# A change to a kernel

A Trainium2 kernel in raw Bass. Each change is traced through the code before it is run; then its result is given, and at the end why.

## The inputs

From the reference program:

~~~python
kernel_name = 'mk_decoder_postln_d4_seqx_r8_4b12df'
~~~

The reference program's inputs, by name, type and shape:

~~~text
x: float32 [32, 128, 128]
ctx_768: float32 [32, 128, 96]
mask_BxS_bf1: bool [32, 128]
mask_BxS2_bf1: bool [32, 128]
L0_attn_Wq: float32 [128, 128]
L0_attn_bq: float32 [128]
L0_attn_Wk: float32 [128, 128]
L0_attn_bk: float32 [128]
L0_attn_Wv: float32 [128, 128]
L0_attn_bv: float32 [128]
L0_attn_Wp: float32 [128, 128]
L0_attn_bp: float32 [128]
L0_attn_bias_table: float32 [249, 16]
L0_attn_temperature: float32 [1]
L0_xattn_Wq: float32 [128, 128]
L0_xattn_Wk: float32 [96, 128]
L0_xattn_Wv: float32 [96, 128]
L0_xattn_W_film_in: float32 [128, 256]
L0_xattn_b_film_in: float32 [256]
L0_xattn_W_film_out: float32 [128, 256]
L0_xattn_b_film_out: float32 [256]
L0_xattn_g_norm_in: float32 [128]
L0_xattn_b_norm_in: float32 [128]
L0_xattn_g_norm_out: float32 [128]
L0_xattn_b_norm_out: float32 [128]
L0_xattn_g_ffn: float32 [128]
L0_xattn_b_ffn: float32 [128]
L0_xattn_W1: float32 [128, 512]
L0_xattn_b1: float32 [512]
L0_xattn_W2: float32 [512, 128]
L0_xattn_b2: float32 [128]
L0_xattn_log_dt: float32 [128]
L0_xattn_A_re: float32 [128, 64]
L0_xattn_A_im: float32 [128, 64]
L0_xattn_C_re: float32 [128, 64]
L0_xattn_C_im: float32 [128, 64]
L0_xattn_D_skip: float32 [128]
L0_xattn_mod_gate: float32 []
L0_ffn_slot_init: float32 [64, 128]
L0_ffn_slot_scale: float32 [64, 1]
L0_ffn_w1: float32 [64, 256]
L0_ffn_b1: float32 [64]
L0_ffn_w2: float32 [64, 64]
L0_ffn_b2: float32 [64]
L0_ffn_gru_wih: float32 [384, 128]
L0_ffn_gru_whh: float32 [384, 128]
L0_ffn_gru_bih: float32 [384]
L0_ffn_gru_bhh: float32 [384]
L0_ffn_wv: float32 [128, 128]
L0_ffn_bv: float32 [128]
L0_ffn_wo: float32 [128, 128]
L0_ffn_bo: float32 [128]
L0_ffn_tau: float32 [1]
L1_attn_Wq: float32 [128, 128]
L1_attn_bq: float32 [128]
L1_attn_Wk: float32 [128, 128]
L1_attn_bk: float32 [128]
L1_attn_Wv: float32 [128, 128]
L1_attn_bv: float32 [128]
L1_attn_Wo: float32 [128, 128]
L1_attn_bo: float32 [128]
L1_xattn_Wq: float32 [128, 512]
L1_xattn_Wk: float32 [96, 512]
L1_xattn_Wv: float32 [96, 512]
L1_xattn_Wout: float32 [512, 128]
L1_xattn_bout: float32 [128]
L1_ffn_ln1_w: float32 [128]
L1_ffn_ln2_w: float32 [128]
L1_ffn_Wq: float32 [128, 128]
L1_ffn_Wk: float32 [128, 32]
L1_ffn_Wv: float32 [128, 32]
L1_ffn_Wo: float32 [128, 128]
L1_ffn_Wr: float32 [128, 8]
L1_ffn_Wg: float32 [8, 128, 256]
L1_ffn_Wu: float32 [8, 128, 256]
L1_ffn_Wd: float32 [8, 256, 128]
L2_attn_Wq: float32 [128, 128]
L2_attn_bq: float32 [128]
L2_attn_Wk: float32 [128, 128]
L2_attn_bk: float32 [128]
L2_attn_Wv: float32 [128, 128]
L2_attn_bv: float32 [128]
L2_attn_Wo: float32 [128, 128]
L2_attn_bo: float32 [128]
L2_xattn_Wq: float32 [128, 128]
L2_xattn_bq: float32 [128]
L2_xattn_Wk: float32 [96, 128]
L2_xattn_bk: float32 [128]
L2_xattn_Wv: float32 [96, 128]
L2_xattn_bv: float32 [128]
L2_xattn_W1: float32 [128, 256]
L2_xattn_b1: float32 [256]
L2_xattn_W2: float32 [256, 128]
L2_xattn_b2: float32 [128]
L2_ffn_We: float32 [8, 128, 128]
L2_ffn_be: float32 [8, 128]
L2_ffn_Wg: float32 [8, 128]
L2_ffn_bg: float32 [8]
L3_attn_W_qkv: float32 [128, 3072]
L3_attn_W_out: float32 [1024, 128]
L3_xattn_Wq: float32 [128, 128]
L3_xattn_bq: float32 [128]
L3_xattn_Wk: float32 [96, 128]
L3_xattn_bk: float32 [128]
L3_xattn_Wv: float32 [96, 128]
L3_xattn_bv: float32 [128]
L3_xattn_Wo: float32 [128, 128]
L3_xattn_bo: float32 [128]
L3_ffn_gate_w: float32 [8, 128]
L3_ffn_gate_b: float32 [8]
L3_ffn_expert_w: float32 [8, 128, 128]
L3_ffn_expert_b: float32 [8, 128]
~~~

## The kernel

This version passes the check below. Parts that the changes do not touch are left out, as marked.

~~~python
from contextlib import ExitStack
import numpy as np
import concourse.bass as bass
from concourse import mybir
ALU = mybir.AluOpType
ACT = mybir.ActivationFunctionType
AX = mybir.AxisListType
F32 = mybir.dt.float32
BF16 = mybir.dt.bfloat16
U8 = mybir.dt.uint8
U32 = mybir.dt.uint32
I32 = mybir.dt.int32
P = 128
# ... lines 14 to 16 left out
STEPS = NB // 2
D64 = 64
# ... lines 19 to 29 left out
        self.sem, self.base, self.per = sem, base, per
    def at(self, step, n):
        return step * self.per + (self.base + n)
class Signals:
    def __init__(self, nc):
        self.nc, self.last, self.of = nc, {}, (0, "")
# ... lines 36 to 39 left out
        self.last, self.of = {}, (self.of[0] + 1, name)
# ... lines 41 to 46 left out
        self.last[name] = (c, steps)
# ... lines 48 to 50 left out
    def ring(self, name, n, per, steps=STEPS):
# ... lines 52 to 61 left out
def host_pack(I):
    A = []
# ... lines 64 to 212 left out
class Kernel:
# ... lines 214 to 218 left out
        self.X = self.sb("X", [P, NB, DM], F32)
# ... lines 220 to 231 left out
        self.bank = [ctx.enter_context(nc.psum_tensor(f"bank{i}", [P, 512], F32)) for i in range(8)]
# ... lines 233 to 244 left out
    def sb(self, name, shape, dt):
        return self.ctx.enter_context(self.nc.sbuf_tensor(name, shape, dt))
# ... lines 247 to 258 left out
def load_stage(k):
    nc = k.nc
    with nc.Block() as block:
        @block.sync
        def _(sp):
            k.load_weights(sp, "const")
            k.load_weights(sp, STAGES[0])
            sp.dma_start(k.X[:], k.x.rearrange("b t d -> t b d")).then_inc(k.x_loaded, 16)
# ... lines 267 to 290 left out
def store_stage(k):
    with k.nc.Block() as block:
        @block.sync
        def _(sp):
            sp.dma_start(k.out.rearrange("b t d -> t b d"), k.X[:]).then_inc(k.stored, 16)
# ... lines 296 to 302 left out
class Tail:
    def __init__(self, k, ctx, name, steps=STEPS):
# ... lines 305 to 307 left out
        self.st = ctx.enter_context(k.nc.sbuf_tensor(name + "st", [P, 2, 6], F32))
        self.mv = ctx.enter_context(k.nc.sbuf_tensor(name + "mv", [P, 2, 2], F32))
        self.rs = ctx.enter_context(k.nc.sbuf_tensor(name + "rstd", [P, 2, 2], F32))
        self.summed = sig.pair("summed", 1, steps)
# ... lines 312 to 316 left out
    def stats(self, dve, t, s):
        nc = self.nc
        dve.wait_ge(self.summed[s].sem, self.summed[s].at(t, 1))
# ... lines 320 to 323 left out
    def rstd(self, pool, t, s):
        nc = self.nc
        pool.wait_ge(self.moments[s].sem, self.moments[s].at(t, 1))
        nc.gpsimd.tensor_tensor(self.rs[:, s, 0:1], self.mv[:, s, 1:2], self.k.eps[:, 0:1],
                                ALU.add).then_inc(self.var_eps[s].sem, 1)
        pool.wait_ge(self.var_eps[s].sem, self.var_eps[s].at(t, 1))
        nc.gpsimd.tensor_tensor(self.rs[:, s, 1:2], self.rs[:, s, 0:1], self.k.neg_half[:, 0:1],
                                ALU.pow).then_inc(self.rstd_sb[s].sem, 1)
    def apply(self, dve, t, s):
        nc = self.nc
        dve.wait_ge(self.rstd_sb[s].sem, self.rstd_sb[s].at(t, 1))
        nc.vector.tensor_scalar(self.k.X[:, 2 * t + s, :], self.r[:, s, :], self.mv[:, s, 0:1],
                                self.rs[:, s, 1:2], ALU.subtract, ALU.mult).then_inc(self.written[s].sem, 1)
def attention8(k, stage, name, cross=False, bias=False, mlp=False, grouped=None, scale=D8 ** -0.5):
    k.sig.new_stage(name)
    nc, sig = k.nc, k.sig
    with ExitStack() as ctx:
        def sb(what, shape, dt=F32):
            return ctx.enter_context(nc.sbuf_tensor(f"{name}_{what}", shape, dt))
        xs = sb("xs", [P, 2, DM])
# ... lines 344 to 365 left out
        v1 = sb("v1", [P, 2, H16, D8 + 1])
        nm = sb("nm", [P, 2, H16], BF16)
        nmT = sb("nmT", [P, 2, P], BF16)
        pT = sb("pT", [P, 2, H16, P])
        rs = sb("rs", [P, 2, H16])
        o = sb("o", [P, 2, DM])
        oT = sb("oT", [P, 2, P])
        xb = sb("xb", [P, 2, DM])
        tail = Tail(k, ctx, name)
# ... lines 375 to 377 left out
        A, B, C, O = k.bank[0], k.bank[1], k.bank[2], k.bank[3]
        ring = k.bank[4:8]
# ... lines 380 to 399 left out
        p_sb = sig.pair("p_sb", 4)
        o_ps = sig.pair("o_ps")
        o_sb = sig.pair("o_sb")
# ... lines 403 to 405 left out
        xb_sb = sig.pair("xb_sb")
        rs_sb = sig.pair("rs_sb")
        const = sig.one("stage_const", 4, 1)
        with nc.Block() as block:
# ... lines 410 to 413 left out
            def _(pool):
                def stage_in(t):
                    for s in range(2):
                        pool.wait_ge(xT_ps[s].sem, xT_ps[s].at(t, 0))
                        if grouped is not None:
                            pool.wait_ge(xn_sb[s].sem, xn_sb[s].at(t, 0))
                        else:
                            pool.wait_ge(xb_sb[s].sem, xb_sb[s].at(t, 0))
                        if cross:
                            pool.wait_ge(v_ps[s].sem, v_ps[s].at(t, 0))
                            nc.gpsimd.tensor_copy(cs[:, s, :], k.ctxT[:, 2 * t + s, :])
                        nc.gpsimd.tensor_copy(xs[:, s, :], k.X[:, 2 * t + s, :]).then_inc(staged[s].sem, 1)
                def spread_queries(t):
# ... lines 427 to 429 left out
                    for s in range(2):
                        if grouped is not None:
                            pool.wait_ge(turned_sb[s].sem, turned_sb[s].at(t, 1))
                            pool.wait_ge(p_sb[s].sem, p_sb[s].at(t, 0))
# ... lines 434 to 437 left out
                        pool.wait_ge(p_sb[s].sem, p_sb[s].at(t, 0))
# ... lines 439 to 442 left out
                def residual(t):
                    for s in range(2):
                        if grouped is None:
                            pool.wait_ge(r_sb[s].sem, r_sb[s].at(t, 0))
                            pool.wait_ge(staged[s].sem, staged[s].at(t, 1))
                            nc.gpsimd.tensor_tensor(xb[:, s, :], xs[:, s, :], k.w(name + "bo"),
                                                    ALU.add).then_inc(xb_sb[s].sem, 1)
# ... lines 450 to 454 left out
                nc.gpsimd.memset(v1[:], 1.0).then_inc(const.sem, 1)
# ... lines 456 to 468 left out
            def _(act):
# ... lines 470 to 475 left out
                def projected(t):
                    for s in range(2):
                        act.wait_ge(xT_ps[s].sem, xT_ps[s].at(t, 1))
                        nc.scalar.activation(xT[:, s, :], A[:, 0:P], ACT.Copy).then_inc(xT_sb[s].sem, 1)
# ... lines 480 to 488 left out
                def exponentials(t):
                    for s in range(2):
# ... lines 491 to 493 left out
                        for j in range(4):
# ... lines 495 to 497 left out
                            nc.scalar.activation(
                                pT[:, s, 4 * j:4 * j + 4, :].rearrange("p h q -> p (h q)"), ring[j][:], ACT.Exp,
                                scale=sc[:, 1:2] if bias else scale).then_inc(p_sb[s].sem, 1)
                def outputs(t):
                    for s in range(2):
                        act.wait_ge(oT_ps[s].sem, oT_ps[s].at(t, 1))
                        nc.scalar.activation(oT[:, s, :], A[:, 0:P], ACT.Copy).then_inc(oT_sb[s].sem, 1)
# ... lines 505 to 524 left out
            def _(dve):
# ... lines 526 to 549 left out
                def values(t):
                    dve.wait_ge(v_ps[1].sem, v_ps[1].at(t, 1))
                    for s in range(2):
# ... lines 553 to 555 left out
                        if grouped is not None:
                            nc.vector.tensor_copy(v1[:, s, :, 0:D8], v).then_inc(v_sb[s].sem, 1)
# ... lines 558 to 561 left out
                def maxima(t):
                    for s in range(2):
                        for j in range(4):
# ... lines 565 to 567 left out
                            nc.vector.tensor_reduce(
                                nm[:, s, 4 * j:4 * j + 4], ring[j][:].rearrange("p (h q) -> p h q", q=P),
                                AX.X, ALU.max, negate=True).then_inc(max_read[j].sem, 1)
                def normalised(t):
                    for s in range(2):
                        dve.wait_ge(o_ps[s].sem, o_ps[s].at(t, 1))
                        ov = O[:, 0:H16 * (D8 + 1)].rearrange("p (h d) -> p h d", d=D8 + 1)
                        nc.vector.reciprocal(rs[:, s, :], ov[:, :, D8]).then_inc(rs_sb[s].sem, 1)
                        dve.wait_ge(rs_sb[s].sem, rs_sb[s].at(t, 1))
                        dve.wait_ge(oT_ps[s].sem, oT_ps[s].at(t, 0))
                        nc.vector.tensor_tensor(
                            o[:, s, :].rearrange("p (h d) -> p h d", d=D8), ov[:, :, 0:D8],
                            rs[:, s, :].unsqueeze(2).to_broadcast([P, H16, D8]), ALU.mult).then_inc(o_sb[s].sem, 1)
                def summed(t):
                    for s in range(2):
                        dve.wait_ge(y_ps[s].sem, y_ps[s].at(t, 1))
                        dve.wait_ge(x_out[s].sem, x_out[s].at(t, 0))
                        if grouped is None:
                            dve.wait_ge(xb_sb[s].sem, xb_sb[s].at(t, 1))
# ... lines 587 to 599 left out
                if bias:
# ... lines 601 to 606 left out
                    nc.vector.reciprocal(sc[:, 1:2], sc[:, 2:3]).then_inc(const.sem, 1)
# ... lines 608 to 619 left out
            def _(pe):
                def project(t, before):
                    for s in range(2):
# ... lines 623 to 627 left out
                        nc.tensor.transpose(A[:, 0:P], src_x[:, s, :], ident).then_inc(xT_ps[s].sem, 1)
# ... lines 629 to 647 left out
                def score(t):
                    for s in range(2):
                        pe.wait_ge(km16_sb[s].sem, km16_sb[s].at(t, 1))
                        for j in range(4):
                            if s == 0:
                                pe.wait_ge(p_sb[1].sem, p_sb[1].at(t, 0))
# ... lines 654 to 664 left out
                    for s in range(2):
# ... lines 666 to 675 left out
                        for j in range(4):
                            if s == 0:
                                pe.wait_ge(max_read[j].sem, max_read[j].at(t, 2))
                            else:
                                pe.wait_ge(p_sb[0].sem, p_sb[0].at(t, j + 1))
# ... lines 681 to 693 left out
                def weigh(t):
                    for s in range(2):
                        pe.wait_ge(p_sb[s].sem, p_sb[s].at(t, 4))
                        pe.wait_ge(v_sb[s].sem, v_sb[s].at(t, 1))
                        if s == 0:
                            pe.wait_ge(o_sb[1].sem, o_sb[1].at(t, 0))
                        else:
                            pe.wait_ge(o_sb[0].sem, o_sb[0].at(t, 1))
                        for h in range(H16):
                            last = nc.tensor.matmul(O[:, h * (D8 + 1):(h + 1) * (D8 + 1)], pT[:, s, h, :],
                                                    v1[:, s, h, :], start=True, stop=True)
                        last.then_inc(o_ps[s].sem, 1)
                def project_out(t, after):
                    for s in range(2):
                        pe.wait_ge(o_sb[s].sem, o_sb[s].at(t, 1))
                        if s == 1:
                            pe.wait_ge(oT_sb[0].sem, oT_sb[0].at(t, 1))
                        elif after is not None:
# ... lines 712 to 714 left out
                        nc.tensor.transpose(A[:, 0:P], o[:, s, :], ident).then_inc(oT_ps[s].sem, 1)
# ... lines 716 to 718 left out
                        elif s == 1:
# ... lines 720 to 726 left out
                        elif after is not None:
                            pe.wait_ge(k_sb[1].sem, k_sb[1].at(after, 1))
                        for c in range(2):
                            last = nc.tensor.matmul(B[:, P * c:P * c + P], k.w(name + "W1")[:, P * c:P * c + P],
# ... lines 731 to 751 left out
def attention64(k, stage, name, heads, cross=False, rope=False, scale=D64 ** -0.5):
# ... lines 753 to 755 left out
    UN = heads // 4
    VN = heads * D64 // 512
    W1 = D64 + 1
    QK = 2 * C2 if rope else C2
    ANY = QK + 2 * VN + 2
    with ExitStack() as ctx:
        def sb(what, shape, dt=F32):
            return ctx.enter_context(nc.sbuf_tensor(f"{name}_{what}", shape, dt))
        xs = sb("xs", [P, 2, DM])
        cs = sb("cs", [DC, 2, P])
        xT = sb("xT", [P, 2, P])
        qk = sb("qk", [P, 2, C2, 2, P])
        qk16 = sb("qk16", [P, 2, C2, 2, P], BF16) if rope else qk
        turned = sb("turned", [P, 2, 2, 2 * P]) if rope else None
        v1 = sb("v1", [P, 2, heads, W1])
# ... lines 771 to 782 stand in the diff
        staged = sig.pair("staged")
        xT_ps = sig.pair("xT_ps")
        xT_sb = sig.pair("xT_sb")
        proj_ps = sig.ring("proj_ps", 2, ANY // 2)
        proj_read = sig.ring("proj_read", 2, (ANY - 2 - (QK if rope else 0)) // 2)
        turned_sb = sig.one("turned_units", QK, STEPS)
        qk_sb = sig.one("qk_units", QK, STEPS)
        qk16_sb = sig.one("qk16_sb", 2, STEPS)
        filled = sig.ring("scores_in_bank", UN, 4)
        max_read = sig.ring("max_read", UN, 2)
# ... lines 793 to 795 left out
        p_sb = sig.pair("p_sb", UN)
        o_ps = sig.pair("o_units_ps", UN)
        rs_sb = sig.pair("rs_units", UN)
        o_sb = sig.pair("o_units", UN)
        oT_ps = sig.pair("oT_banks_ps", C2 // 4)
        oT_sb = sig.pair("oT_banks", C2 // 4)
        xb_sb = sig.pair("xb_sb")
        const = sig.one("stage_const", 1, 1)
        def unit_heads(j):
            return [8 * (j // 2) + 2 * i + j % 2 for i in range(4)]
        with nc.Block() as block:
            @block.sync
            def _(sp):
                k.load_weights(sp, k.next_stage(stage))
            @block.gpsimd
            def _(pool):
                nc.gpsimd.memset(nm[:], 0.0)
# ... lines 813 to 827 stand in the diff
                        pool.wait_ge(turned_sb.sem, turned_sb.at(t, u + 1))
                        nc.gpsimd.tensor_tensor(qk[:, u // C2, u % C2].rearrange("p s q -> p (s q)"),
                                                turned[:, u % 2, 0, :], turned[:, u % 2, 1, :],
                                                ALU.add).then_inc(qk_sb.sem, 1)
                    for s in range(2):
                        if not rope:
                            pool.wait_ge(tail.summed[s].sem, tail.summed[s].at(t, 0))
# ... lines 835 to 842 stand in the diff
                act.wait_ge(const.sem, const.base + 1)
                with act.Fori(0, STEPS) as t:
                    for s in range(2):
                        act.wait_ge(xT_ps[s].sem, xT_ps[s].at(t, 1))
                        nc.scalar.activation(xT[:, s, :], A[:, 0:P], ACT.Copy).then_inc(xT_sb[s].sem, 1)
                    for u in range(0 if rope else QK):
                        act.wait_ge(proj_ps[u % 2].sem, proj_ps[u % 2].at(t, u // 2 + 1))
                        nc.scalar.activation(qk[:, u // (C2 // 2), 2 * (u % (C2 // 2)):2 * (u % (C2 // 2)) + 2]
                                             .rearrange("p c s q -> p (c s q)"), proj[u % 2][:],
                                             ACT.Copy).then_inc(proj_read[u % 2].sem, 1)
                    for s in range(2):
                        act.wait_ge(o_ps[s].sem, o_ps[s].at(t, 0))
                        for i in range(VN):
                            u = QK + VN * s + i
                            act.wait_ge(proj_ps[u % 2].sem, proj_ps[u % 2].at(t, u // 2 + 1))
                            nc.scalar.activation(v1[:, s, 8 * i:8 * i + 8, 0:D64],
                                                 proj[u % 2][:].rearrange("p (h d) -> p h d", d=D64),
                                                 ACT.Copy).then_inc(proj_read[u % 2].sem, 1)
                    for s in range(2):
                        act.wait_ge(nmT_ps[s].sem, nmT_ps[s].at(t, 1))
                        nc.scalar.activation(nmT[:, s, :], A[:, 0:P // 2].bitcast(BF16),
                                             ACT.Copy).then_inc(nmT_sb[s].sem, 1)
                        for j in range(UN):
                            if j == 0 and s == 0:
                                act.wait_ge(o_ps[1].sem, o_ps[1].at(t, 0))
                            elif j == 0:
                                act.wait_ge(o_ps[0].sem, o_ps[0].at(t, UN))
                            act.wait_ge(filled[j].sem, filled[j].at(t, 3 + s))
                            nc.scalar.activation(pT[:, 4 * j:4 * j + 4, :].rearrange("p h q -> p (h q)"), ring[j][:],
                                                 ACT.Exp, scale=scale).then_inc(p_sb[s].sem, 1)
                        for i in range(C2 // 4):
                            act.wait_ge(oT_ps[s].sem, oT_ps[s].at(t, i + 1))
                            nc.scalar.activation(oT[:, 4 * i:4 * i + 4, :].rearrange("p c q -> p (c q)"), A[:],
                                                 ACT.Copy).then_inc(oT_sb[s].sem, 1)
            @block.vector
            def _(dve):
                dve.wait_ge(k.loaded[stage], 16)
                dve.wait_ge(const.sem, const.base + 1)
                with dve.Fori(0, STEPS) as t:
                    for u in range(QK if rope else 0):
# ... lines 883 to 887 left out
                        nc.vector.tensor_tensor(turned[:, u % 2].rearrange("p a q -> p (a q)"), proj[u % 2][:],
                                                k.w("rope64"), ALU.mult).then_inc(turned_sb.sem, 1)
                    for i in range(2 if rope else 0):
# ... lines 891 to 893 left out
                    for s in range(2):
                        for j in range(UN):
                            dve.wait_ge(filled[j].sem, filled[j].at(t, 1 + s))
                            if j == 0:
                                dve.wait_ge(nmT_ps[s].sem, nmT_ps[s].at(t, 0))
                            nc.vector.tensor_reduce(
                                nm[:, s, 4 * j:4 * j + 4], ring[j][:].rearrange("p (h q) -> p h q", q=P),
                                AX.X, ALU.max, negate=True).then_inc(max_read[j].sem, 1)
                        dve.wait_ge(max_read[UN - 1].sem, max_read[UN - 1].at(t, 1 + s))
                        nc.vector.tensor_copy(nm[:, s, D64:D64 + heads], nm[:, s, 0:heads]).then_inc(nm_sb[s].sem, 1)
# ... lines 904 to 911 stand in the diff
                            elif j == 0:
                                dve.wait_ge(oT_ps[0].sem, oT_ps[0].at(t, C2 // 4))
# ... lines 914 to 927 stand in the diff
            @block.tensor
            def _(pe):
                pe.wait_ge(k.loaded[stage], 16)
                if cross:
                    pe.wait_ge(k.ctx_loaded, 16)
                with pe.Fori(0, STEPS) as t:
                    def bank_free(u):
                        b = u % 2
                        n = u // 2
                        if n == 0:
                            pe.wait_ge(tail.summed[b].sem, tail.summed[b].at(t, 0))
                        elif rope and u - 2 < QK:
# ... lines 940 to 942 left out
                    def reads_before(u):
                        return len([v for v in range(u % 2, u, 2) if not (rope and v < QK)])
                    for s in range(2):
# ... lines 946 to 950 left out
                        nc.tensor.transpose(A[:, 0:P], xs[:, s, :], ident).then_inc(xT_ps[s].sem, 1)
# ... lines 952 to 955 left out
                    for u in range(QK):
                        bank_free(u)
                        if rope:
# ... lines 959 to 965 left out
                        for i, (w, c) in enumerate(parts):
                            last = nc.tensor.matmul(proj[u % 2][:, 256 * i:256 * i + 256], k.w(w)[:, P * c:P * c + P],
                                                    mov, start=True, stop=True)
                        last.then_inc(proj_ps[u % 2].sem, 1)
                    for s in range(2):
                        for i in range(VN):
                            u = QK + VN * s + i
                            bank_free(u)
                            nc.tensor.matmul(proj[u % 2][:], src[:, s, :], k.w(name + "Wv")[:, 512 * i:512 * i + 512],
                                             start=True, stop=True).then_inc(proj_ps[u % 2].sem, 1)
                    if rope:
                        pe.wait_ge(qk16_sb.sem, qk16_sb.at(t, 2))
                    else:
                        for b in range(2):
                            pe.wait_ge(proj_read[b].sem, proj_read[b].at(t, QK // 2))
# ... lines 981 to 987 stand in the diff
                                nc.tensor.matmul(ring[j][:], k.ident_bf[:], k.causal[:, 0].rearrange("p h q -> p (h q)"),
                                                 start=True, stop=False, skip_group_check=True)
                            for i, h in enumerate(unit_heads(j)):
                                b0 = D64 * (h % 2)
                                last = nc.tensor.matmul(ring[j][:, P * i:P * i + P], qk16[b0:b0 + D64, 0, h // 2, s, :],
                                                        qk16[b0:b0 + D64, 1, h // 2, s, :], start=not rope, stop=True,
                                                        skip_group_check=True)
                            last.then_inc(filled[j].sem, 1)
                    for s in range(2):
                        pe.wait_ge(nm_sb[s].sem, nm_sb[s].at(t, 1))
                        if s == 0:
                            pe.wait_ge(xT_sb[1].sem, xT_sb[1].at(t, 1))
                        else:
                            pe.wait_ge(oT_sb[0].sem, oT_sb[0].at(t, C2 // 4))
                        nc.tensor.transpose(A[:, 0:P // 2].bitcast(BF16), nm[:, s, :],
                                            k.ident_bf[:]).then_inc(nmT_ps[s].sem, 1)
                        pe.wait_ge(nmT_sb[s].sem, nmT_sb[s].at(t, 1))
                        for j in range(UN):
# ... lines 1006 to 1012 stand in the diff
                            for i, h in enumerate(unit_heads(j)):
                                b0 = D64 * (h % 2)
                                dst = ring[j][:, P * i:P * i + P]
                                nc.tensor.matmul(dst, qk[b0:b0 + D64, 1, h // 2, s, :], qk[b0:b0 + D64, 0, h // 2, s, :],
                                                 start=not rope, stop=False, skip_group_check=True)
                                last = nc.tensor.matmul(dst, k.head_row[b0:b0 + D64, 4 * j + i, :],
                                                        nmT[b0:b0 + D64, s, :], start=False, stop=True,
                                                        skip_group_check=True)
                            last.then_inc(filled[j].sem, 1)
                        if s == 0:
                            for b in range(2):
# ... lines 1024 to 1037 stand in the diff
                        for i in range(C2 // 4):
                            if i >= 1:
                                pe.wait_ge(oT_sb[s].sem, oT_sb[s].at(t, i))
                            for c in range(4):
                                last = nc.tensor.transpose(A[:, P * c:P * c + P],
                                                           o[:, 8 * i + 2 * c:8 * i + 2 * c + 2, :]
                                                           .rearrange("p h d -> p (h d)"), ident)
                            last.then_inc(oT_ps[s].sem, 1)
                        pe.wait_ge(oT_sb[s].sem, oT_sb[s].at(t, C2 // 4))
                        u = QK + 2 * VN + s
                        for c in range(C2):
                            last = nc.tensor.matmul(proj[u % 2][:, 0:P], oT[:, c, :],
# ... lines 1050 to 1052 left out
def attention_relu(k, stage, name):
    k.sig.new_stage(name)
    nc, sig = k.nc, k.sig
    with ExitStack() as ctx:
        def sb(what, shape, dt=F32):
            return ctx.enter_context(nc.sbuf_tensor(f"{name}_{what}", shape, dt))
        xs = sb("xs", [P, 2, DM])
        xb = sb("xb", [P, 2, DM])
# ... lines 1061 to 1066 left out
        tail = Tail(k, ctx, name)
        bank = lambda s, i: k.bank[4 * s + i]
# ... lines 1069 to 1074 left out
        y_ps, xb_sb = sig.pair("y_ps"), sig.pair("xb_sb")
        with nc.Block() as block:
# ... lines 1077 to 1080 left out
            def _(pool):
                pool.wait_ge(k.loaded[stage], 16)
                with pool.Fori(0, STEPS) as t:
                    for s in range(2):
                        pool.wait_ge(xT_ps[s].sem, xT_ps[s].at(t, 0))
                        nc.gpsimd.tensor_copy(xs[:, s, :], k.X[:, 2 * t + s, :]).then_inc(staged[s].sem, 1)
                    for s in range(2):
                        pool.wait_ge(tail.summed[s].sem, tail.summed[s].at(t, 0))
                        pool.wait_ge(staged[s].sem, staged[s].at(t, 1))
                        nc.gpsimd.tensor_tensor(xb[:, s, :], xs[:, s, :], k.w(name + "bo"),
                                                ALU.add).then_inc(xb_sb[s].sem, 1)
                    for s in range(2):
                        tail.rstd(pool, t, s)
# ... lines 1094 to 1108 left out
            def _(dve):
                dve.wait_ge(k.loaded[stage], 16)
                with dve.Fori(0, STEPS) as t:
# ... lines 1112 to 1123 left out
                    for s in range(2):
                        dve.wait_ge(y_ps[s].sem, y_ps[s].at(t, 1))
                        dve.wait_ge(xb_sb[s].sem, xb_sb[s].at(t, 1))
                        nc.vector.tensor_tensor(tail.r[:, s, :], bank(s, 3)[:, 0:DM], xb[:, s, :],
                                                ALU.add).then_inc(tail.summed[s].sem, 1)
# ... lines 1129 to 1132 left out
            def _(pe):
                pe.wait_ge(k.loaded[stage], 16)
                with pe.Fori(0, STEPS) as t:
                    for s in range(2):
                        pe.wait_ge(staged[s].sem, staged[s].at(t, 1))
                        pe.wait_ge(aT_sb[s].sem, aT_sb[s].at(t, 0))
                        nc.tensor.transpose(bank(s, 0)[:, 0:P], xs[:, s, :], k.w("ident")).then_inc(xT_ps[s].sem, 1)
# ... lines 1140 to 1146 left out
                    for s in range(2):
                        pe.wait_ge(kr_sb[s].sem, kr_sb[s].at(t, 1))
                        pe.wait_ge(tail.summed[s].sem, tail.summed[s].at(t, 0))
# ... lines 1150 to 1160 left out
def attention_linear(k, stage, name):
    k.sig.new_stage(name)
    nc, sig = k.nc, k.sig
    with ExitStack() as ctx:
        def sb(what, shape, dt=F32):
            return ctx.enter_context(nc.sbuf_tensor(f"{name}_{what}", shape, dt))
        HT = sb("HT", [P, NB, P])
        xs = sb("xs", [P, 2, DM])
        staged = sig.pair("staged")
        xT_ps, xT_sb = sig.pair("xT_ps"), sig.pair("xT_sb")
        with nc.Block() as block:
            @block.gpsimd
            def _(pool):
                with pool.Fori(0, STEPS) as t:
                    for s in range(2):
                        pool.wait_ge(xT_ps[s].sem, xT_ps[s].at(t, 0))
                        nc.gpsimd.tensor_copy(xs[:, s, :], k.X[:, 2 * t + s, :]).then_inc(staged[s].sem, 1)
# ... lines 1178 to 1186 left out
            def _(pe):
                with pe.Fori(0, STEPS) as t:
                    for s in range(2):
                        pe.wait_ge(staged[s].sem, staged[s].at(t, 1))
                        pe.wait_ge(xT_sb[s].sem, xT_sb[s].at(t, 0))
                        nc.tensor.transpose(k.bank[s][:, 0:P], xs[:, s, :], k.w("ident")).then_inc(xT_ps[s].sem, 1)
# ... lines 1193 to 1197 left out
        v1 = sb("v1", [P, 2, 2, DM])
# ... lines 1199 to 1209 left out
        with nc.Block() as block:
            @block.gpsimd
            def _(pool):
                nc.gpsimd.memset(v1[:], 1.0).then_inc(ones_set.sem, 1)
# ... lines 1214 to 1234 left out
            def _(dve):
                dve.wait_ge(ones_set.sem, ones_set.base + 1)
                dve.wait_ge(k.loaded[stage], 16)
                with dve.Fori(0, STEPS) as t:
# ... lines 1239 to 1253 left out
                    for s in range(2):
# ... lines 1255 to 1266 left out
                        nc.vector.reciprocal(rden[:, s, :], den[:, s, :]).then_inc(rden_sb[s].sem, 1)
# ... lines 1268 to 1302 left out
        tail = Tail(k, ctx, name)
        staged = sig.pair("staged")
        y_back = sig.pair("y_ps")
        with nc.Block() as block:
# ... lines 1307 to 1310 left out
            def _(pool):
                with pool.Fori(0, STEPS) as t:
                    for s in range(2):
                        pool.wait_ge(y_back[s].sem, y_back[s].at(t, 0))
                        nc.gpsimd.tensor_copy(xs[:, s, :], HT[:, 2 * t + s, :]).then_inc(staged[s].sem, 1)
# ... lines 1316 to 1318 left out
            def _(dve):
                with dve.Fori(0, STEPS) as t:
                    for s in range(2):
                        dve.wait_ge(y_back[s].sem, y_back[s].at(t, 1))
                        dve.wait_ge(tail.written[s].sem, tail.written[s].at(t, 0))
                        nc.vector.tensor_tensor(tail.r[:, s, :], k.bank[s][:, 0:P], k.X[:, 2 * t + s, :],
                                                ALU.add).then_inc(tail.summed[s].sem, 1)
# ... lines 1326 to 1329 left out
            def _(pe):
                with pe.Fori(0, STEPS) as t:
                    for s in range(2):
                        pe.wait_ge(staged[s].sem, staged[s].at(t, 1))
                        pe.wait_ge(tail.summed[s].sem, tail.summed[s].at(t, 0))
                        nc.tensor.transpose(k.bank[s][:, 0:P], xs[:, s, :], k.w("ident")).then_inc(y_back[s].sem, 1)
def film_conv(k, stage, name):
# ... lines 1337 to 1344 left out
    with ExitStack() as outer:
        def keep(what, shape, dt=F32):
            return outer.enter_context(nc.sbuf_tensor(f"{name}_{what}", shape, dt))
# ... lines 1348 to 1351 left out
        with ExitStack() as mid:
            def hold(what, shape, dt=F32):
                return mid.enter_context(nc.sbuf_tensor(f"{name}_{what}", shape, dt))
# ... lines 1355 to 1357 left out
            with ExitStack() as ctx:
                def sb(what, shape, dt=F32):
                    return ctx.enter_context(nc.sbuf_tensor(f"{name}_{what}", shape, dt))
# ... lines 1361 to 1479 left out
            with ExitStack() as ctx:
                def sb(what, shape, dt=F32):
                    return ctx.enter_context(nc.sbuf_tensor(f"{name}_{what}", shape, dt))
                bank = lambda s, i: k.bank[4 * s + i]
                xs = sb("xs", [P, 2, DM])
                cx = sb("cx", [DC, 2, P])
                xb = sb("xb", [P, 2, DM])
# ... lines 1487 to 1499 left out
                st, mv, rs = sb("st", [P, 2, 6]), sb("mv", [P, 2, 2]), sb("rs", [P, 2, 2])
# ... lines 1501 to 1509 left out
                cx_sb, xb_sb, v_ps, v_sb = (sig.pair(n) for n in ("cx_sb", "xb_sb", "v_ps", "v_sb"))
                amT_ps, amT_sb, cT_ps, cT_sb, film_ps, film_sb = (
                    sig.pair(n) for n in ("amT_ps", "amT_sb", "cT_ps", "cT_sb", "film_ps", "film_sb"))
                halves, moments, var_eps, rstd = (sig.pair(n) for n in ("halves", "moments", "var_eps", "rstd"))
                lg_sb, ln_sb, u1_sb, u_sb = (sig.pair(n) for n in ("lg_sb", "ln_sb", "u1_sb", "u_sb"))
                with nc.Block() as block:
                    @block.gpsimd
                    def _(pool):
                        with pool.Fori(0, STEPS) as t:
                            for s in range(2):
# ... lines 1520 to 1524 left out
                                nc.gpsimd.tensor_copy(xb[:, s, :], k.X[:, 2 * t + s, :]).then_inc(xb_sb[s].sem, 1)
                            for s in range(2):
# ... lines 1527 to 1530 left out
                                nc.gpsimd.tensor_tensor(rs[:, s, 1:2], rs[:, s, 0:1], k.neg_half[:, 0:1],
                                                        ALU.pow).then_inc(rstd[s].sem, 1)
# ... lines 1533 to 1591 left out
                    def _(dve):
                        def carry(s):
                            nc.vector.tensor_copy(k.carry[:, 2 + s:3 + s], k.carry[:, 0:1])
                        def stage_x(t):
                            for s in range(2):
                                if not isinstance(t, int) or t:
                                    dve.wait_ge(xT_ps[s].sem, xT_ps[s].at(t, 0))
                                nc.vector.tensor_copy(xs[:, s, :], k.X[:, 2 * t + s, :]).then_inc(xs_sb[s].sem, 1)
                        def best(t, stage_next=True):
# ... lines 1601 to 1642 left out
                            for s in range(2):
                                dve.wait_ge(den_sb[s].sem, den_sb[s].at(t, 1))
                                nc.vector.reciprocal(rden[:, s, :], den[:, s, :]).then_inc(rden_sb[s].sem, 1)
# ... lines 1646 to 1656 left out
                        def normed(t):
                            for s in range(2):
                                dve.wait_ge(xb_sb[s].sem, xb_sb[s].at(t, 1))
                                nc.vector.bn_stats(st[:, s, :], xb[:, s, :]).then_inc(halves[s].sem, 1)
# ... lines 1661 to 1669 left out
                            for s in range(2):
                                dve.wait_ge(rstd[s].sem, rstd[s].at(t, 1))
# ... lines 1672 to 1691 left out
                    def _(pe):
                        def front(t):
                            first = isinstance(t, int) and t == 0
                            for s in range(2):
# ... lines 1696 to 1698 left out
                                nc.tensor.transpose(bank(s, 0)[:, 0:P], xs[:, s, :], k.w("ident")).then_inc(xT_ps[s].sem, 1)
# ... lines 1700 to 1797 left out
        with ExitStack() as ctx:
            def sb(what, shape, dt=F32):
                return ctx.enter_context(nc.sbuf_tensor(f"{name}_{what}", shape, dt))
# ... lines 1801 to 1807 left out
            st, mv, rs = sb("st_b", [P, 2, 2, 6]), sb("mv_b", [P, 2, 2, 2]), sb("rs_b", [P, 2, 2, 2])
# ... lines 1809 to 1814 left out
            with nc.Block() as block:
# ... lines 1816 to 1868 left out
                def _(dve):
# ... lines 1870 to 1877 left out
                    with dve.Fori(0, STEPS) as t:
# ... lines 1879 to 1901 left out
                        for s in range(2):
                            dve.wait_ge(lno_sb[s].sem, lno_sb[s].at(t, 1))
                            dve.wait_ge(tail.written[s].sem, tail.written[s].at(t, 0))
                            nc.vector.tensor_tensor(tail.r[:, s, :], lno[:, s, :], k.X[:, 2 * t + s, :],
                                                    ALU.add).then_inc(tail.summed[s].sem, 1)
# ... lines 1907 to 1921 left out
                            nc.tensor.matmul(hid_bank[c][:, 0:2 * P], k.w(name + "W1")[:, P * c:P * c + P],
                                             hT[:].rearrange("p s t -> p (s t)"), start=True,
                                             stop=True).then_inc(hid_ps[c].sem, 1)
# ... lines 1925 to 1931 left out
def slots(k, stage, name):
    k.sig.new_stage(name)
    nc, sig = k.nc, k.sig
    with ExitStack() as ctx:
        def sb(what, shape, dt=F32):
            return ctx.enter_context(nc.sbuf_tensor(f"{name}_{what}", shape, dt))
# ... lines 1938 to 1949 left out
        A, B = k.bank[0], k.bank[1]
        with nc.Block() as block:
            @block.vector
            def _(dve):
# ... lines 1954 to 1968 left out
                nc.vector.tensor_copy(hsT[:], A[:, 0:NS]).then_inc(hsT_sb.sem, 1)
# ... lines 1970 to 1979 left out
            def _(pe):
                pe.wait_ge(slot_sb.sem, slot_sb.base + 1)
                nc.tensor.transpose(A[:, 0:NS], slot[:], k.w("ident")[0:NS, 0:NS]).then_inc(hsT_ps.sem, 1)
# ... lines 1983 to 1989 left out
        xs = sb("xs", [P, 2, DM])
        xT = sb("xT", [P, 2, P])
        hT = sb("hT", [NS, 2, P])
        bank = lambda s, i: k.bank[4 * s + i]
# ... lines 1994 to 1997 left out
        with nc.Block() as block:
            @block.gpsimd
            def _(pool):
                with pool.Fori(0, STEPS) as t:
                    for s in range(2):
                        pool.wait_ge(xT_ps[s].sem, xT_ps[s].at(t, 0))
                        nc.gpsimd.tensor_copy(xs[:, s, :], k.X[:, 2 * t + s, :]).then_inc(staged[s].sem, 1)
# ... lines 2005 to 2059 left out
        xb = sb("xb", [P, 2, DM])
        tail = Tail(k, ctx, name)
        staged, xb_sb = sig.pair("staged"), sig.pair("xb_sb")
# ... lines 2063 to 2217 left out
def router(k, stage, name, source, XT, L, rms):
    k.sig.new_stage(name)
    nc, sig = k.nc, k.sig
    with ExitStack() as ctx:
        def sb(what, shape, dt=F32):
            return ctx.enter_context(nc.sbuf_tensor(f"{name}_r_{what}", shape, dt))
        xs = sb("xs", [P, 2, DM])
# ... lines 2225 to 2235 left out
        bank = lambda s, i: k.bank[4 * s + i]
# ... lines 2237 to 2290 left out
def top2(k, name, L, W):
    k.sig.new_stage(name)
    nc, sig = k.nc, k.sig
    with ExitStack() as ctx:
        def sb(what, shape, dt=F32):
            return ctx.enter_context(nc.sbuf_tensor(f"{name}_t_{what}", shape, dt))
# ... lines 2297 to 2343 left out
def experts_gated(k, stage, name, M, HT, W):
    k.sig.new_stage(name)
    nc, sig = k.nc, k.sig
    with ExitStack() as ctx:
        def sb(what, shape, dt=F32):
            return ctx.enter_context(nc.sbuf_tensor(f"{name}_e_{what}", shape, dt))
# ... lines 2350 to 2355 left out
        tail = Tail(k, ctx, name + "e_")
# ... lines 2357 to 2444 left out
def experts_linear(k, stage, name, XT, W):
    k.sig.new_stage(name)
    nc, sig = k.nc, k.sig
    with ExitStack() as ctx:
        def sb(what, shape, dt=F32):
            return ctx.enter_context(nc.sbuf_tensor(f"{name}_e_{what}", shape, dt))
# ... lines 2451 to 2456 left out
        xb = sb("xb", [P, 2, DM])
        tail = Tail(k, ctx, name)
        bank = lambda s, i: k.bank[4 * s + i]
        staged = sig.pair("staged")
        wT_ps, wT_sb = sig.pair("wT_ps"), sig.pair("wT_sb")
        bias_ps, xb_sb = sig.pair("bias_ps"), sig.pair("xb_sb")
# ... lines 2463 to 2525 left out
def sequence_gates(k, stage, name, XT, G):
    k.sig.new_stage(name)
    nc, sig = k.nc, k.sig
    with ExitStack() as ctx:
        def sb(what, shape, dt=F32):
            return ctx.enter_context(nc.sbuf_tensor(f"{name}_g_{what}", shape, dt))
        xs = sb("xs", [P, 2, DM])
# ... lines 2533 to 2604 left out
def experts_gelu(k, stage, name, XT, G):
    k.sig.new_stage(name)
    nc, sig = k.nc, k.sig
    with ExitStack() as ctx:
        def sb(what, shape, dt=F32):
            return ctx.enter_context(nc.sbuf_tensor(f"{name}_e_{what}", shape, dt))
        ge = sb("ge", [P, 2, NE, 2, P])
        gI = sb("gI", [P, 2, NE, P])
        tail = Tail(k, ctx, name)
# ... lines 2614 to 2743 left out
~~~

## The check

Each version is built for the chip and then run in the instruction-level simulator with its race detector on. The run must end, and the outputs must be finite and agree with the reference within bounds. A version can fail by a data race, a semaphore race, a deadlock, NaN or inf, wrong values, a read of memory that it has not written, or a refusal by the build. The simulator fills memory that was never written with NaN and refuses most reads of bytes that still belong to an earlier tile.

## Change 1, to the kernel above

~~~diff
--- before.py
+++ after.py
@@ -771,12 +771,12 @@
         nm = sb("nm", [P, 2, P], BF16)
         nmT = sb("nmT", [P, 2, P], BF16)
         pT = sb("pT", [P, heads, P])
-        rs = sb("rs", [P, 4])
+        rs = sb("rs", [P, 2, UN, 4])
         o = sb("o", [P, heads, D64])
         oT = sb("oT", [P, C2, P])
         xb = sb("xb", [P, 2, DM])
         tail = Tail(k, ctx, name)
-        A, proj, O = k.bank[0], k.bank[1:3], k.bank[3]
+        A, proj = k.bank[0], k.bank[1:3]
         ring = k.bank[4:8]
         ident = k.w("ident")
         src = cs if cross else xT
@@ -813,15 +813,15 @@
                 nc.gpsimd.memset(v1[:], 1.0).then_inc(const.sem, 1)
                 pool.wait_ge(k.loaded[stage], 16)
                 pool.wait_ge(k.ctx_loaded, 16)
-                with pool.Fori(0, STEPS) as t:
+                def stage_in(t):
                     for s in range(2):
                         pool.wait_ge(xT_ps[s].sem, xT_ps[s].at(t, 0))
                         if cross:
                             pool.wait_ge(nmT_ps[s].sem, nmT_ps[s].at(t, 0))
+                            pool.wait_ge(xb_sb[s].sem, xb_sb[s].at(t, 0))
                             nc.gpsimd.tensor_copy(cs[:, s, :], k.ctxT[:, 2 * t + s, :])
-                        if rope:
-                            pool.wait_ge(tail.summed[s].sem, tail.summed[s].at(t, 0))
                         nc.gpsimd.tensor_copy(xs[:, s, :], k.X[:, 2 * t + s, :]).then_inc(staged[s].sem, 1)
+                def add_turned(t):
                     for u in range(QK if rope else 0):
                         if u == 0:
                             pool.wait_ge(p_sb[1].sem, p_sb[1].at(t, 0))
@@ -835,8 +835,15 @@
                             pool.wait_ge(staged[s].sem, staged[s].at(t, 1))
                             nc.gpsimd.tensor_tensor(xb[:, s, :], xs[:, s, :], k.w(name + "bo"),
                                                     ALU.add).then_inc(xb_sb[s].sem, 1)
+                stage_in(0)
+                with pool.Fori(0, STEPS - 1) as t:
+                    add_turned(t)
+                    stage_in(t + 1)
                     for s in range(2):
                         tail.rstd(pool, t, s)
+                add_turned(STEPS - 1)
+                for s in range(2):
+                    tail.rstd(pool, STEPS - 1, s)
             @block.scalar
             def _(act):
                 act.wait_ge(k.loaded[stage], 16)
@@ -904,8 +911,8 @@
                     for s in range(2):
                         for j in range(UN):
                             dve.wait_ge(o_ps[s].sem, o_ps[s].at(t, j + 1))
-                            ov = O[:, 0:4 * W1].rearrange("p (h d) -> p h d", d=W1)
-                            nc.vector.reciprocal(rs[:], ov[:, :, D64]).then_inc(rs_sb[s].sem, 1)
+                            ov = ring[j][:, 0:4 * W1].rearrange("p (h d) -> p h d", d=W1)
+                            nc.vector.reciprocal(rs[:, s, j, :], ov[:, :, D64]).then_inc(rs_sb[s].sem, 1)
                             dve.wait_ge(rs_sb[s].sem, rs_sb[s].at(t, j + 1))
                             if j == 0 and s == 0:
                                 dve.wait_ge(oT_ps[1].sem, oT_ps[1].at(t, 0))
@@ -914,14 +921,14 @@
                             h0 = unit_heads(j)[0]
                             nc.vector.tensor_tensor(
                                 o[:, h0:h0 + 7:2, :], ov[:, :, 0:D64],
-                                rs[:].unsqueeze(2).to_broadcast([P, 4, D64]), ALU.mult).then_inc(o_sb[s].sem, 1)
+                                rs[:, s, j, :].unsqueeze(2).to_broadcast([P, 4, D64]), ALU.mult).then_inc(o_sb[s].sem, 1)
                         u = QK + 2 * VN + s
                         dve.wait_ge(proj_ps[u % 2].sem, proj_ps[u % 2].at(t, u // 2 + 1))
                         dve.wait_ge(tail.written[s].sem, tail.written[s].at(t, 0))
                         if not rope:
                             dve.wait_ge(xb_sb[s].sem, xb_sb[s].at(t, 1))
-                        nc.vector.tensor_tensor(tail.r[:, s, :], proj[u % 2][:, 0:P], (xs if rope else xb)[:, s, :],
-                                                ALU.add).then_inc(tail.summed[s].sem, 1)
+                        nc.vector.tensor_tensor(tail.r[:, s, :], proj[u % 2][:, 0:P],
+                                                k.X[:, 2 * t + s, :] if rope else xb[:, s, :], ALU.add).then_inc(tail.summed[s].sem, 1)
                         tail.stats(dve, t, s)
                     for s in range(2):
                         tail.apply(dve, t, s)
@@ -981,7 +988,7 @@
                     for s in range(2):
                         for j in range(UN):
                             if s == 0:
-                                pe.wait_ge(p_sb[1].sem, p_sb[1].at(t, 0))
+                                pe.wait_ge(o_sb[1].sem, o_sb[1].at(t, 0))
                             else:
                                 pe.wait_ge(max_read[j].sem, max_read[j].at(t, 1))
                             if rope:
@@ -1006,7 +1013,7 @@
                             if s == 0:
                                 pe.wait_ge(max_read[j].sem, max_read[j].at(t, 2))
                             else:
-                                pe.wait_ge(p_sb[0].sem, p_sb[0].at(t, j + 1))
+                                pe.wait_ge(o_sb[0].sem, o_sb[0].at(t, j + 1))
                             if rope:
                                 nc.tensor.matmul(ring[j][:], k.ident_bf[:], k.causal[:, 1].rearrange("p h q -> p (h q)"),
                                                  start=True, stop=False, skip_group_check=True)
@@ -1024,14 +1031,8 @@
                                 pe.wait_ge(proj_read[b].sem, proj_read[b].at(t, reads_before(ANY - 2 + b)))
                         for j in range(UN):
                             pe.wait_ge(p_sb[s].sem, p_sb[s].at(t, j + 1))
-                            if j >= 1:
-                                pe.wait_ge(o_sb[s].sem, o_sb[s].at(t, j))
-                            elif s == 0:
-                                pe.wait_ge(o_sb[1].sem, o_sb[1].at(t, 0))
-                            else:
-                                pe.wait_ge(o_sb[0].sem, o_sb[0].at(t, UN))
                             for i, h in enumerate(unit_heads(j)):
-                                last = nc.tensor.matmul(O[:, i * W1:(i + 1) * W1], pT[:, 4 * j + i, :], v1[:, s, h, :],
+                                last = nc.tensor.matmul(ring[j][:, i * W1:(i + 1) * W1], pT[:, 4 * j + i, :], v1[:, s, h, :],
                                                         start=True, stop=True)
                             last.then_inc(o_ps[s].sem, 1)
                         pe.wait_ge(o_sb[s].sem, o_sb[s].at(t, UN))
~~~

### Trace

1. The diff, in order.
- `rs` goes from [P,4] to [P,2,UN,4], and the name `O` (bank 3) goes.
- Pool: the step body splits into `stage_in` and `add_turned`. The cross branch gains a wait on `xb_sb`, and the rope wait on `summed` goes.
- Pool: staging of step t+1 moves before `rstd` of step t, with a prologue and an epilogue.
- DVE: outputs are read from `ring[j]` and reciprocals go to `rs[:, s, j, :]`.
- DVE: the rope residual comes from `k.X`.
- PE: both guards on `p_sb` become guards on `o_sb`.
- PE: the value matmuls write `ring[j]` and lose their three `o_sb` waits.

2. Shapes. `ring = k.bank[4:8]` has four banks, already indexed by j < UN. The output of unit j is 4*65 = 260 fp32, or 1040 bytes, inside a 2 KiB bank. `ov` reads exactly the 260 columns that the four matmuls write. `rs[:, s, j, :]` is [P,4], and its broadcast matches `[P, 4, D64]`. At UN = 4, `rs` grows from 16 to 128 bytes per partition.

3. Does the value matmul overwrite scores that ACT still reads? PE executes `pe.wait_ge(p_sb[s].sem, p_sb[s].at(t, j + 1))` before the unit-j matmuls, and that increment sits on the Exp that reads `ring[j]`. At j=0, ACT may be reading bank 5 while PE writes bank 4, which are different banks. At j=UN-1 the same wait holds for the last Exp. Closed, the bank-collision rule included.

4. Can the next scores overwrite outputs before DVE reads them? In step 0, s=0, `o_sb[1].at(0,0)` is the base value and nothing is pending. For the second pass of s=1, PE waits `o_sb[0].at(t, j+1)`, incremented by the multiply that reads `ov` from `ring[j]`. Its reciprocal is earlier and was itself waited for. At the start of step t+1, `o_sb[1].at(t+1,0)` means all UN units of step t. The first pass of s=1 and the second pass of s=0 wait on `max_read[j]`, counts 1 and 2, and no outputs lie in those banks then. Nor is anything lost with `p_sb`, since `o_sb` of a unit follows its `o_ps`, which follows its `p_sb`.

5. Accumulation bits. Value matmuls have `start=True, stop=True`; by the Trainium skill's PSUM page a start clears the bits of the bank on those quadrants, not the data. Finished neighbours keep their values. The next rope scores begin with a `start=True` matmul over all 512 columns; without rope each head's first matmul starts, and its partner follows at once. No open group is interrupted. The group check meets unskipped matmuls in banks used with `skip_group_check=True`; each carries its own start and stop, and no printed line shows a group left open.

6. With the per-unit `o_sb` waits gone, PE can finish all UN outputs before DVE handles unit 0. Is scratch overwritten? The old single `rs` would have been exposed; now each (s, j) has its own slot. Slot (0,0) is rewritten in step t+1 after `o_ps[0].at(t+1,1)`, which follows PE's wait for the step-t `o_sb` values. The `o` tile keeps its j==0 waits on `oT_ps`, and PE keeps `o_sb[s].at(t, UN)` before the transposes. `pT` is rewritten for s=1 only after `o_ps[0].at(t, UN)`. All hold.

7. Pool order. Trip 0: `stage_in(0)`, `add_turned(0)`, `stage_in(1)`, `rstd(0)`. Trip 1: `add_turned(1)`, `stage_in(2)`, `rstd(1)`. Trip STEPS-2 stages block pair STEPS-1; afterwards come `add_turned(STEPS-1)` and its rstd. Each step is staged once, the highest X index is 2*(STEPS-1)+1 = NB-1, and the increment totals are unchanged.

8. Does `xs` get overwritten too soon? For rope, the only remaining reader is the PE transpose, since the residual now uses X; `xT_ps[s].at(t+1,0)` covers it. For cross, the reader `xb = xs + bo` is covered by the new `xb_sb` wait at t+1. A call with neither cross nor rope would lack that wait, and one with both would wait on an `xb_sb` that is never incremented. The call sites are left out, so neither is charged.

9. `cs` for t+1: its readers are the K and V matmuls of step t, issued before `nmT_ps[s]` of step t. The Trainium skill's TensorE page says matmuls complete in program order, so `nmT_ps[s].at(t+1,0)` covers them. The later `staged` increment is on the xs copy after the cs copy; each Q7 core finishes its share of one before the next, and completion needs all eight.

10. Can staging before `rstd(t)` form a cycle? `stage_in(t+1)` needs PE to reach the s=1 nm transpose of step t. That needs `oT_sb[0]` of step t, hence DVE's s=0 outputs. DVE then does the s=0 sum, needing `written.at(t,0)`, the apply of t-1, fed by `rstd(t-1)` from the preceding trip. `xb_sb` of step t was issued in `add_turned(t)`. PE's `summed.at(t,0)` also concerns t-1. In rope, `turned_sb` of step t needs DVE past apply(t-1). No edge returns to `rstd(t)`, so there is no cycle.

11. Early `staged` lets PE enter t+1 sooner. Bank A was drained through PE's own `oT_sb[s].at(t, C2 // 4)`; proj banks wait on `summed`; rings wait on `o_sb`. Rope's rewriting of `qk` waits `p_sb[1].at(t,0)`. `xb` of t+1 waits `summed.at(t+1,0)`.

12. Rope residual: DVE reads `k.X[:, 2t+s]`, the same fp32 bytes that `xs` copied. `apply(t)` overwrites that block only after `rstd_sb`, which follows moments and therefore `summed[s]`. `stage_in(t+1)` reads blocks 2t+2 and 2t+3, disjoint from apply(t), and precedes `rstd(t+1)`. One PSUM and one SBUF input are legal for VectorE.

13. The riskiest new access is the value matmul into a ring bank; it is closed by `p_sb` before it and by `o_sb[0].at(t, j + 1)` or `o_sb[1].at(t, 0)` after it. The remaining doubt is in unseen call sites and the group check. The forecast is a pass.

Verdict before the run: it passes the check (chance of passing: 87 in 100).

### Result

The version passed the check.

## Why change 1 passed

A near version failed with a data race:

~~~text
RaceCondition: Single-core race (core 0)
WRITE(L1_xattn__rs) without proper synchronization with prior op READ(L1_xattn__rs) which is DVE instruction #4009, but this WRITE is only synchronized with DVE instructions through #4008.
Prior Instruction I-3768 : DVE TensorTensor wait:S[L1_xattn_5_oT_banks_ps1]>=R[DVE_DVE___fori_3733_i_snap_3736] out=[dt.float32@L1_xattn__o_set:[[512, 128], [128, 4], [1, 64]]] in=[dt.float32@bank4_set:[[512, 128], [65, 4], [1, 64]], dt.float32@L1_xattn__rs_set:[[4, 128], [1, 4], [0, 64]]] op=AluOpType.mult  update:S[L1_xattn_5_o_units0]++1
[cut]
~~~

From that version to this one:

~~~diff
--- before.py
+++ after.py
@@ -772,5 +772,5 @@
         nmT = sb("nmT", [P, 2, P], BF16)
         pT = sb("pT", [P, heads, P])
-        rs = sb("rs", [P, 4])
+        rs = sb("rs", [P, 2, UN, 4])
         o = sb("o", [P, heads, D64])
         oT = sb("oT", [P, C2, P])
@@ -913,5 +913,5 @@
                             dve.wait_ge(o_ps[s].sem, o_ps[s].at(t, j + 1))
                             ov = ring[j][:, 0:4 * W1].rearrange("p (h d) -> p h d", d=W1)
-                            nc.vector.reciprocal(rs[:], ov[:, :, D64]).then_inc(rs_sb[s].sem, 1)
+                            nc.vector.reciprocal(rs[:, s, j, :], ov[:, :, D64]).then_inc(rs_sb[s].sem, 1)
                             dve.wait_ge(rs_sb[s].sem, rs_sb[s].at(t, j + 1))
                             if j == 0 and s == 0:
@@ -922,5 +922,5 @@
                             nc.vector.tensor_tensor(
                                 o[:, h0:h0 + 7:2, :], ov[:, :, 0:D64],
-                                rs[:].unsqueeze(2).to_broadcast([P, 4, D64]), ALU.mult).then_inc(o_sb[s].sem, 1)
+                                rs[:, s, j, :].unsqueeze(2).to_broadcast([P, 4, D64]), ALU.mult).then_inc(o_sb[s].sem, 1)
                         u = QK + 2 * VN + s
                         dve.wait_ge(proj_ps[u % 2].sem, proj_ps[u % 2].at(t, u // 2 + 1))
~~~

The place most easily broken is the DVE scratch `rs`. The old PE code waited `o_sb[s].at(t, j)` before the value matmuls of unit j, so `o_ps` for that unit, which DVE awaits before its reciprocal, also implied that the previous unit's multiply had finished reading `rs`. The change removes those waits and puts each unit in its own `ring[j]`.

The near version kept one `rs` of [P, 4]. Its message names the pair's buffer: a WRITE of `L1_xattn__rs` against the READ by the DVE TensorTensor that reads `bank4` and increments `o_units0`, the multiply of unit 0 for s=0. The write is likely the next unit's `nc.vector.reciprocal(rs[:], ...)`. Both are on DVE, but the checker demands a wait, and none covers that multiply.

`nc.vector.reciprocal(rs[:, s, j, :], ov[:, :, D64])` gives each (s, j) its own slot. A slot is written again only in the next step, after `o_ps[s].at(t, j + 1)`, and PE gets there only past `o_sb` waits on the earlier step.

The rule, from the message: between two compute instructions on DVE, a write that follows a read of the same bytes still needs a wait or an explicit drain that covers the read. The skill's DVE page measures only same-engine read-after-write; for this order harm on the chip is not run.

The trace in hindsight. The forecast was right. Step 6 decided it: it saw that PE may now run ahead, that a single `rs` "would have been exposed", and that per-(s, j) slots close it. Step 4 supplies the `o_sb` waits behind it. Step 8 left the call sites open, and step 5 rested on a guess about the group check; the pass settles both for the calls this kernel makes, in the simulator only.

To carry over. When a change removes a cross-engine wait because its PSUM bank is no longer shared, check which same-engine scratch reuse that wait also ordered, such as a reciprocal buffer rewritten once per unit.
